# A change to a kernel

A Trainium2 kernel in Tile for eight cores. Each change is traced through the code before it is run; then its result is given, and at the end why.

## The inputs

From the reference program:

~~~python
kernel_name = 'mk_prb_d1_jaxref_r8_c0c512'
~~~

The reference program's inputs, by name, type and shape, before any split over the cores:

~~~text
L0_attn_hidden_states: bfloat16 [2, 512, 512]
L0_attn_qkv_w: bfloat16 [12288, 512]
L0_attn_out_w: bfloat16 [512, 4096]
L0_attn_gate_w: bfloat16 [4096, 512]
L0_attn_norm_w: bfloat16 [4096]
L0_ffn_W_base: bfloat16 [512, 512]
L0_ffn_b_base: bfloat16 [512]
L0_ffn_W_router: bfloat16 [8, 512]
L0_ffn_A: bfloat16 [8, 16, 512]
L0_ffn_B: bfloat16 [8, 512, 16]
~~~

## The kernel

This version passes the check below.

~~~python
import ml_dtypes
import numpy as np
from contextlib import ExitStack
import concourse.bass as bass
from concourse import mybir
F32 = mybir.dt.float32
BF16 = mybir.dt.bfloat16
AF = mybir.ActivationFunctionType
ALU = mybir.AluOpType
GROUPS = [list(range(8))]
ALL = ("core_a", "core_b", "hbm")
PIECES = [
    (0, (0, 1, 2, 3), 0, 512),
    (1, (0,), 0, 512),
    (1, (1,), 0, 512),
    (1, (2,), 0, 512),
    (1, (3,), 0, 256),
    (1, (3,), 256, 512),
]
ZP = [(0, (0, 1, 2, 3)), (1, (0, 1))]
def input_shard_spec():
    return {
        "L0_attn_qkv_w": (ALL, None),
        "L0_attn_gate_w": (ALL, None),
        "L0_attn_out_w": (None, ALL),
        "L0_attn_norm_w": (ALL,),
    }
def _slopes():
    h = np.arange(32, dtype=np.float64) + 1.0
    base = 1.0 / 2.0 ** (8.0 / 32)
    factor = 1.0 - 1 / (31 + 1e-05) + 1e-05
    return (base**h) * factor
def _decay_table():
    d = np.arange(256)[None, :] - np.arange(128)[:, None]
    e = np.exp(-_slopes()[None, :, None] * np.maximum(d, 0)[:, None, :]) * (d >= 0)[:, None, :]
    e = np.concatenate([e, e[:, :, 0:128]], axis=2)
    e = e.reshape(128, 8, 4, 384).transpose(1, 0, 2, 3)
    return np.ascontiguousarray(e).astype(ml_dtypes.bfloat16)
def _chunk_table():
    sl = _slopes().reshape(8, 1, 4, 1)
    qd = np.exp(-sl * (np.arange(256) + 1.0))
    qd = np.broadcast_to(qd, (8, 128, 4, 256)).reshape(8, 128, 1024)
    m = 128 * np.arange(2)[None, None, :, None] + np.arange(128)[None, :, None, None]
    kd = np.exp(-sl.reshape(8, 1, 1, 4) * (255.0 - m)).reshape(8, 128, 8)
    return np.concatenate([qd, kd], axis=2).astype(ml_dtypes.bfloat16)
def kernel(tc, ins, outs):
    nc = tc.nc
    x = ins["L0_attn_hidden_states"]
    qkv_w, gate_w = ins["L0_attn_qkv_w"], ins["L0_attn_gate_w"]
    out_w, norm_w = ins["L0_attn_out_w"], ins["L0_attn_norm_w"]
    W_base, b_base = ins["L0_ffn_W_base"], ins["L0_ffn_b_base"]
    W_router, A, B = ins["L0_ffn_W_router"], ins["L0_ffn_A"], ins["L0_ffn_B"]
    out = outs[0]
    decay_dram = nc.inline_tensor(_decay_table(), name="decay")
    chunk_dram = nc.inline_tensor(_chunk_table(), name="chunk")
    rp = np.arange(128) % 16
    sel_np = np.zeros((128, 4, 128), ml_dtypes.bfloat16)
    for j in range(4):
        sel_np[np.arange(128), j, 64 + 16 * j + rp] = 1.0
    selx_np = np.zeros((128, 4, 128), ml_dtypes.bfloat16)
    for c in range(4):
        selx_np[np.arange(128), c, 16 * c + rp] = 1.0
        selx_np[np.arange(128), c, 64 + 16 * c + rp] = 1.0
    sel_np = np.concatenate([sel_np[:, 0:2], selx_np], axis=1)
    sel_dram = nc.inline_tensor(sel_np.reshape(128, 768), name="selmat")
    with ExitStack() as ctx:
        cst = ctx.enter_context(tc.tile_pool(name="cst", bufs=1))
        wk = ctx.enter_context(tc.tile_pool(name="wk", bufs=2))
        ps = ctx.enter_context(
            tc.tile_pool(name="ps", bufs=2, space=bass.MemoryType.PSUM)
        )
        ctx.enter_context(tc.manual_schedule())
        BUFS = {"proj": 3, "sc": 2, "at": 2, "misc": 1}
        def psum(shape, dt, tag, name):
            return ps.tile(shape, dt, name=name, tag=tag, bufs=BUFS[tag])
        xt = [cst.tile([128, 512], BF16, name=f"xt{i}") for i in range(4)]
        xt2 = [cst.tile([128, 2, 512], BF16, name=f"xu{i}") for i in range(2)]
        W = cst.tile([128, 4, 4, 384], BF16, name="W")
        gT = cst.tile([128, 4, 512], BF16, name="gT")
        owT = cst.tile([128, 4, 512], BF16, name="owT")
        wbT = cst.tile([128, 4, 512], BF16, name="wbT")
        AT = cst.tile([128, 4, 144], BF16, name="AT")
        T = cst.tile([128, 4, 384], BF16, name="T")
        QK = cst.tile([128, 1032], BF16, name="QK")
        nc.sync.dma_start(out=xt[0][:], in_=x[0, 0:128, :])
        tiny = cst.tile([128, 1], F32, name="tiny")
        warm = cst.tile([128, 512], BF16, name="warm")
        nc.vector.memset(tiny[:], 0.0)
        nc.vector.memset(warm[:], 1.0)
        for j in range(1, 4):
            nc.scalar.dma_start(out=xt[j][:], in_=x[0, 128 * j : 128 * j + 128, :])
        nc.scalar.activation(tiny[:], tiny[:], AF.Silu)
        pid = nc.sync.partition_id()
        for h in range(4):
            nc.sync.dma_start_transpose(W[:, :, h], qkv_w[384 * h : 384 * h + 384, :])
        xo = cst.tile([128, 512], BF16, name="xo")
        sel = cst.tile([128, 6, 128], BF16, name="sel")
        nw = cst.tile([128, 4], BF16, name="nw")
        bb = cst.tile([128, 512], BF16, name="bb")
        wr = cst.tile([16, 512], BF16, name="wr")
        bn = cst.tile([128, 4, 8, 16], BF16, name="bn")
        BT = cst.tile([128, 4, 128], BF16, name="BT")
        def own_loads():
            for b in range(2):
                nc.sync.dma_start(
                    out=xo[64 * b : 64 * b + 64, :],
                    in_=x[b].rearrange("(j s p) c -> s j p c", j=4, s=8)[
                        bass.ds(pid, 1)
                    ].rearrange("s j p c -> (s j) p c"),
                )
        def mid_loads():
            for i in range(2):
                nc.sync.dma_start(
                    out=xt2[i][:],
                    in_=x[1, 256 * i : 256 * i + 256, :].rearrange("(t p) c -> p t c", p=128),
                )
            nc.sync.dma_start(
                out=T[:],
                in_=decay_dram[bass.ds(pid, 1)].rearrange("o p h c -> (o p) h c"),
            )
            own_loads()
            with nc.allow_non_contiguous_dma(reason="small"):
                nc.sync.dma_start(out=nw[:], in_=norm_w[:].rearrange("(h p) -> p h", p=128))
            nc.sync.dma_start_transpose(gT[:], gate_w[:, :])
            nc.sync.dma_start_transpose(owT[:], out_w[:, :])
            nc.sync.dma_start(
                out=QK[:], in_=chunk_dram[bass.ds(pid, 1)].rearrange("o p c -> (o p) c")
            )
        def bn_loads():
            with nc.allow_non_contiguous_dma(reason="small"):
                for ob in range(4):
                    nc.gpsimd.dma_start(
                        out=bn[:, ob],
                        in_=B[:, 128 * ob : 128 * ob + 128, :].rearrange("e p r -> p e r"),
                    )
        def late_loads():
            nc.gpsimd.memset(wr[:], 0.0)
            nc.gpsimd.dma_start(out=wr[0:8, :], in_=W_router[:, :])
            nc.sync.dma_start(
                out=sel[:], in_=sel_dram[:, :].rearrange("p (a m) -> p a m", a=6)
            )
            with nc.allow_non_contiguous_dma(reason="small"):
                nc.sync.dma_start(
                    out=bb[:],
                    in_=b_base[:].rearrange("(o c) -> o c", o=1).broadcast_to([128, 512]),
                )
            nc.sync.dma_start_transpose(AT[:, :, 0:128], A[:, :, :].rearrange("e r d -> (e r) d"))
            nc.sync.dma_start_transpose(AT[:, :, 128:144], wr[:])
            nc.sync.dma_start_transpose(wbT[:], W_base[:, :])
            nc.sync.dma_start_transpose(BT[:], bn[:].rearrange("p o e r -> p (o e r)"))
        ident = cst.tile([128, 128], BF16, name="ident")
        nc.gpsimd.affine_select(
            out=ident[:], in_=warm[:, 0:128], pattern=[[-1, 128]],
            compare_op=ALU.is_equal, fill=0.0, base=0, channel_multiplier=1,
        )
        mhalf = cst.tile([128, 1], F32, name="mhalf")
        nc.vector.memset(mhalf[:], -0.5)
        pwm = psum([128, 512], F32, "misc", "pwarm")
        NW = 8
        for i in range(NW):
            nc.tensor.matmul(
                pwm[:], warm[:, 0:128], warm[:], start=(i == 0), stop=(i == NW - 1)
            )
        xnT = [cst.tile([128, 4, 512], BF16, name=f"xnT{b}") for b in range(2)]
        xoT = cst.tile([128, 4, 128], BF16, name="xoT")
        def ln_stats(t):
            st = wk.tile([128, 6], F32, name="st", bufs=9)
            mv = wk.tile([128, 2], F32, name="mv", bufs=9)
            nc.vector.bn_stats(st[:], t)
            nc.vector.bn_aggr(mv[:], st[:])
            return mv
        def ln_rstd(mv):
            rs = wk.tile([128, 1], F32, name="rs", bufs=9)
            ve = wk.tile([128, 1], F32, name="ve", bufs=9)
            nc.vector.tensor_scalar(ve[:], mv[:, 1:2], 1e-5, None, op0=ALU.add)
            nc.gpsimd.tensor_tensor(rs[:], ve[:], mhalf[:], op=ALU.pow)
            return mv, rs
        def ln_norm(t, mr):
            mv, rs = mr
            xn = wk.tile([128, 512], BF16, name="xn", bufs=9)
            nc.vector.tensor_scalar(
                xn[:], t, mv[:, 0:1], rs[:], op0=ALU.subtract, op1=ALU.mult
            )
            return xn
        def transp(xn, t):
            for a in range(2):
                pt = psum([128, 2, 128], BF16, "sc", "pt")
                for k in range(2):
                    c = 128 * (2 * a + k)
                    nc.tensor.transpose(pt[:, k], xn[:, c : c + 128], ident[:])
                nc.scalar.copy(xnT[0][:, 2 * a : 2 * a + 2, t : t + 128], pt[:])
        q, v, s_ = {}, {}, {}
        tg = [cst.tile([128, 4, 512], F32, name=f"tg{b}") for b in range(2)]
        def proj_T(b, lhs, dest, func, scale):
            p = psum([128, 512], F32, "proj", "pp")
            for k in range(4):
                nc.tensor.matmul(
                    p[:], lhs(k), xnT[b][:, k], start=(k == 0), stop=(k == 3)
                )
            nc.scalar.activation(dest, p[:], func, scale=scale)
        def proj_v(b, j):
            p = psum([128, 4, 128], F32, "proj", "pv")
            for k in range(4):
                nc.tensor.matmul(
                    p[:], xnT[b][:, k, 128 * j : 128 * j + 128],
                    W[:, k, :, 256:384],
                    start=(k == 0), stop=(k == 3),
                )
            r = cst.tile([128, 4, 128], BF16, name=f"v{b}{j}")
            nc.scalar.activation(r[:], p[:], AF.Silu)
            v[b, j] = r
        KT = {
            (b, i): cst.tile([128, 2, 2, 256], BF16, name=f"K{b}{i}")
            for b in range(2) for i in range(2)
        }
        def kk(b, h, t):
            return KT[b, h // 2][:, t // 256, h % 2, t % 256 : t % 256 + 128]
        def silu_qk(b, h, o, p):
            if o == 0:
                q[b, h] = cst.tile([128, 512], BF16, name=f"q{b}{h}")
                nc.scalar.activation(q[b, h][:], p[:], AF.Silu)
            else:
                nc.scalar.activation(
                    KT[b, h // 2][:, :, h % 2], p[:].rearrange("p (a c) -> p a c", a=2), AF.Silu
                )
        def half_mm(p, h, o, t, w):
            for k in range(4):
                nc.tensor.matmul(
                    p, W[:, k, h, o : o + 128], xnT[0][:, k, t : t + w],
                    start=(k == 0), stop=(k == 3),
                )
        def half_out(p, h, o, c):
            if o == 0:
                if c == 0:
                    q[0, h] = cst.tile([128, 512], BF16, name=f"q0{h}")
                nc.scalar.activation(q[0, h][:, 256 * c : 256 * c + 256], p[:], AF.Silu)
            else:
                nc.scalar.activation(KT[0, h // 2][:, c, h % 2], p[:], AF.Silu)
        def proj_half(h, o, c):
            p = psum([128, 256], F32, "proj", "ph")
            half_mm(p[:], h, o, 256 * c, 256)
            half_out(p, h, o, c)
        def v_head(p, j, h):
            for k in range(4):
                nc.tensor.matmul(
                    p[:, h], xnT[0][:, k, 128 * j : 128 * j + 128], W[:, k, h, 256:384],
                    start=(k == 0), stop=(k == 3),
                )
        def proj_qk(b, h, o):
            p = psum([128, 512], F32, "proj", "pp")
            for k in range(4):
                nc.tensor.matmul(
                    p[:], W[:, k, h, o : o + 128], xnT[b][:, k], start=(k == 0), stop=(k == 3)
                )
            silu_qk(b, h, o, p)
        def proj_q(b, h):
            proj_qk(b, h, 0)
            q_dec(b, h)
        def proj_k(b, h):
            proj_qk(b, h, 128)
        def proj_g(b, h):
            proj_T(
                b, lambda k: gT[:, k, 128 * h : 128 * h + 128], tg[b][:, h], AF.Tanh, 0.5
            )
        def score(b, h, *chunks):
            for c in chunks:
                p = psum([128, 384], F32, "sc", "psc")
                t = 256 * c
                nc.tensor.matmul(
                    p[:, 0:256], kk(b, h, t), q[b, h][:, t : t + 256],
                    start=True, stop=True,
                )
                nc.tensor.matmul(
                    p[:, 256:384], kk(b, h, t + 128),
                    q[b, h][:, t + 128 : t + 256], start=True, stop=True,
                )
                s = wk.tile([128, 384], BF16, name=f"s{c}", tag=f"s{c}", bufs=8)
                nc.vector.tensor_tensor(s[:], p[:], T[:, h], op=ALU.mult)
                s_[b, c, h] = s
        kt, vd, qd, KV = {}, {}, {}, {}
        def k_tok(b, i):
            kt[b, i] = cst.tile([128, 4, 128], BF16, name=f"kt{b}{i}")
            nc.sync.dma_start_transpose(
                kt[b, i][:], KT[b, i][:, 0].rearrange("p h c -> p (h c)")
            )
        def q_dec(b, h):
            qd[b, h] = cst.tile([128, 256], BF16, name=f"qd{b}{h}")
            nc.gpsimd.tensor_tensor(
                qd[b, h][:], q[b, h][:, 256:512], QK[:, 256 * h : 256 * h + 256], op=ALU.mult
            )
        def v_dec(b, j):
            vd[b, j] = cst.tile([128, 4, 128], BF16, name=f"vd{b}{j}")
            nc.gpsimd.tensor_tensor(
                vd[b, j][:], v[b, j][:],
                QK[:, 1024 + 4 * j : 1028 + 4 * j]
                .rearrange("p (h o) -> p h o", o=1)
                .broadcast_to([128, 4, 128]),
                op=ALU.mult,
            )
        def state(b):
            p = psum([128, 4, 128], F32, "proj", "pkv")
            for h in range(4):
                for j in range(2):
                    nc.tensor.matmul(
                        p[:, h], kt[b, h // 2][:, 2 * (h % 2) + j], vd[b, j][:, h], start=(j == 0), stop=(j == 1)
                    )
            KV[b] = cst.tile([128, 4, 128], BF16, name=f"KV{b}")
            nc.scalar.copy(KV[b][:], p[:])
        y, sq, pa_ = {}, {}, {}
        def av(b, i, tag="at", hs=(0, 1, 2, 3)):
            n = len(hs)
            pa = psum([128, n, 128], F32, tag, "pa")
            for h in hs:
                c = i // 2
                ops = [(v[b, 2 * c][:, h], s_[b, c, h][:, 128 * (i % 2) : 128 * (i % 2) + 128])]
                if i % 2:
                    ops.append((v[b, i][:, h], s_[b, c, h][:, 256:384]))
                if c:
                    r = 128 * (i % 2)
                    ops.append((KV[b][:, h], qd[b, h][:, r : r + 128]))
                for m, (lt, rh) in enumerate(ops):
                    nc.tensor.matmul(
                        pa[:, h - hs[0]], lt, rh, start=(m == 0), stop=(m == len(ops) - 1)
                    )
            if hs[0] == 0:
                y[b, i] = wk.tile([128, 4, 128], BF16, name="y", bufs=4)
                sq[b, i] = wk.tile([128, 4, 128], BF16, name="sq", bufs=4)
            hr = slice(hs[0], hs[0] + n)
            nc.vector.scalar_tensor_tensor(
                y[b, i][:, hr], tg[b][:, hr, 128 * i : 128 * i + 128], 1.0, pa[:],
                op0=ALU.add, op1=ALU.mult,
            )
            pa_[b, i, hs[0]] = pa, hr
        pq_ = {}
        def square(b, i, h0=0):
            pa, hr = pa_[b, i, h0]
            nc.scalar.activation(sq[b, i][:, hr], pa[:], AF.Square)
        sa = {}
        def sumh(b, i):
            hf = wk.tile([128, 2, 128], BF16, name="hf", bufs=4)
            nc.vector.tensor_tensor(hf[:], sq[b, i][:, 0:2], sq[b, i][:, 2:4], op=ALU.add)
            sa[b, i] = hf
        def ssq(b, i):
            if i == 0:
                pq_[b] = psum([128, 4], F32, "misc", "pq")
            src = sa.get((b, i))
            n = 4 if src is None else 2
            if src is None:
                src = sq[b, i]
            for h in range(n):
                nc.tensor.matmul(
                    pq_[b][:, i : i + 1], src[:, h], warm[:, 0:1],
                    start=(h == 0), stop=(h == n - 1),
                )
        ow2 = cst.tile([128, 4, 512], BF16, name="ow2")
        nwf = cst.tile([128, 4], F32, name="nwf")
        def prep_ow():
            nc.vector.tensor_scalar(nwf[:], nw[:], 32.0, None, op0=ALU.mult)
            for h in range(4):
                nc.vector.tensor_scalar(
                    ow2[:, h], owT[:, h], nwf[:, h : h + 1], None, op0=ALU.mult
                )
        NE = range(len(PIECES))
        SH = [[128, len(js), hi - lo] for _, js, lo, hi in PIECES]
        po = [cst.tile(SH[e], BF16, name=f"po{e}") for e in NE]
        rc = [cst.tile(SH[e], BF16, name=f"rc{e}") if e else None for e in NE]
        rd = cst.tile([64, 512], BF16, name="rd")
        ev = [cst.tile(SH[e], BF16, name=f"ev{e}") for e in NE]
        zs = [cst.tile([128, len(js)], F32, name=f"zs{z}") for z, (_, js) in enumerate(ZP)]
        zrows = [slice(64 * b + 16 * js[0], 64 * b + 16 * js[-1] + 16) for b, js in ZP]
        zrt = [cst.tile([128, 8], F32, name=f"zr{z}") for z in range(len(ZP))]
        zr = [zrt[z][zrows[z], :] for z in range(len(ZP))]
        def outproj(b, j, c0=0, c1=512, tag="proj", eng="act"):
            for e, (pb, js, lo, hi) in enumerate(PIECES):
                if pb == b and j in js and lo <= c0 and c1 <= hi:
                    break
            p = psum([128, c1 - c0], F32, tag, "po")
            for h in range(4):
                nc.tensor.matmul(
                    p[:], y[b, j][:, h], ow2[:, h, c0:c1], start=(h == 0), stop=(h == 3)
                )
            dst = po[e][:, js.index(j), c0 - lo : c1 - lo]
            if eng == "act":
                nc.scalar.copy(dst, p[:])
            else:
                nc.vector.tensor_copy(dst, p[:])
        base = cst.tile([128, 512], F32, name="base")
        F = {}
        def ffn_b():
            ph = psum([128, 136], F32, "proj", "phl")
            for k in range(4):
                nc.tensor.matmul(ph[:], xoT[:, k], AT[:, k, 0:136], start=(k == 0), stop=(k == 3))
            lg = wk.tile([128, 8], F32, name="lg")
            hh = wk.tile([128, 128], F32, name="hh")
            nc.vector.tensor_copy(lg[:], ph[:, 128:136])
            nc.vector.tensor_copy(hh[:], ph[:, 0:128])
            mx = wk.tile([128, 8], F32, name="mx")
            ix = wk.tile([128, 8], mybir.dt.uint32, name="ix")
            nc.vector.max(out=mx[:], in_=lg[:])
            nc.vector.max_index(out=ix[:], in_max=mx[:], in_values=lg[:])
            ixf = wk.tile([128, 2], F32, name="ixf")
            nc.vector.tensor_copy(ixf[:], ix[:, 0:2])
            df = wk.tile([128, 1], F32, name="df")
            nc.vector.tensor_tensor(df[:], mx[:, 0:1], mx[:, 1:2], op=ALU.subtract)
            th = wk.tile([128, 1], F32, name="th")
            nc.scalar.activation(th[:], df[:], AF.Tanh, scale=0.5)
            io8 = wk.tile([128, 8], F32, name="io8")
            nc.gpsimd.iota(
                io8[:], pattern=[[1, 8]], base=0, channel_multiplier=0,
                allow_small_or_imprecise_dtypes=True,
            )
            xb = wk.tile([128, 512], F32, name="xb")
            nc.gpsimd.tensor_tensor(xb[:], xo[:], bb[:], op=ALU.add)
            F.update(th=th, io8=io8, xb=xb, hh=hh, ixf=ixf)
        def ffn_c():
            w12 = wk.tile([128, 2], F32, name="w12")
            nc.vector.tensor_scalar(w12[:, 0:1], F["th"][:], 1.0, None, op0=ALU.add)
            nc.vector.tensor_scalar(
                w12[:, 1:2], F["th"][:], -1.0, 1.0, op0=ALU.mult, op1=ALU.add
            )
            cb = wk.tile([128, 2, 8], F32, name="cb")
            for i in range(2):
                nc.vector.tensor_scalar(
                    cb[:, i], F["io8"][:], F["ixf"][:, i : i + 1], w12[:, i : i + 1],
                    op0=ALU.is_equal, op1=ALU.mult,
                )
            cmb = wk.tile([128, 8], F32, name="cmb")
            nc.vector.tensor_tensor(cmb[:], cb[:, 0], cb[:, 1], op=ALU.add)
            hw = wk.tile([128, 8, 16], BF16, name="hw")
            nc.vector.tensor_tensor(
                hw[:], F["hh"][:].rearrange("p (e r) -> p e r", e=8),
                cmb[:].rearrange("p (e o) -> p e o", o=1).broadcast_to([128, 8, 16]),
                op=ALU.mult,
            )
            F["hw"] = hw
        def ffn_d():
            pw = psum([128, 128], BF16, "proj", "pw")
            nc.tensor.transpose(pw[:], F["hw"][:].rearrange("p e r -> p (e r)"), ident[:])
            hwT = wk.tile([128, 128], BF16, name="hwT")
            nc.vector.tensor_copy(hwT[:], pw[:])
            pf = psum([128, 512], F32, "proj", "pf")
            for k in range(4):
                nc.tensor.matmul(pf[:], xoT[:, k], wbT[:, k], start=(k == 0), stop=False)
            nc.tensor.matmul(pf[:], hwT[:], BT[:].rearrange("p o c -> p (o c)"), start=False, stop=True)
            nc.vector.tensor_tensor(base[:], pf[:], F["xb"][:], op=ALU.add)
        rr = [cst.tile([128, 1], F32, name=f"rr{b}") for b in range(2)]
        def z_send(z):
            b, js = ZP[z]
            nc.vector.tensor_scalar(
                zs[z][:], pq_[b][:, js[0] : js[-1] + 1], 4096 * 1e-5 / 8, None, op0=ALU.add
            )
            s = SEMS.pop(0)
            inc = cc.remote_dma_broadcast_einops(
                zr[z], zs[z][:], remote_sem=s,
                rearrange="R (S p) j -> S (j p) R", sizes={"p": 16},
            )
            cc.wait_inc(s, inc, acquire=[zr[z]])
        def z_finish(z):
            b, js = ZP[z]
            o = zrows[z]
            ms = wk.tile([128, 1], F32, name="ms")
            nc.vector.tensor_reduce(
                ms[o, :], zr[z], axis=mybir.AxisListType.X, op=ALU.add
            )
            nc.gpsimd.tensor_tensor(rr[b][o, :], ms[o, :], mhalf[o, :], op=ALU.pow)
        zx = cst.tile([128, 2, 4], F32, name="zx")
        zxr = cst.tile([128, 8], F32, name="zxr")
        rrx = cst.tile([128, 1], F32, name="rrx")
        XR = {3: slice(0, 64), 4: slice(64, 128), 5: slice(64, 128)}
        bxt = [cst.tile([128, n, 128 // n], F32, name=f"bx{n}") for n in (1, 2)]
        bx = {3: bxt[0][:, 0], 4: bxt[1][:, 0], 5: bxt[1][:, 1]}
        rx = {
            e: cst.tile([128, (PIECES[e][3] - PIECES[e][2]) // 4], BF16, name=f"rx{e}")
            for e in (3, 4, 5)
        }
        def base_x(n):
            o = 64 * (n - 1)
            r = 96 + 16 * (n - 1)
            for c in range(4):
                nc.sync.dma_start(
                    out=bxt[n - 1][o + 16 * c : o + 16 * c + 16],
                    in_=base[r : r + 16, :].rearrange("p (n c f) -> p n c f", n=n, c=4)[:, :, c],
                )
        def zx_send():
            nc.vector.tensor_scalar(
                zx[:],
                pq_[1][:, 2:4].rearrange("p (j o) -> p j o", o=1).broadcast_to([128, 2, 4]),
                4096 * 1e-5 / 8, None, op0=ALU.add,
            )
            s = SEMS.pop(0)
            inc = cc.remote_dma_broadcast_einops(
                zxr[:], zx[:].rearrange("p j c -> p (j c)"), remote_sem=s,
                rearrange="R (S p) j -> S (j p) R", sizes={"p": 16},
            )
            cc.wait_inc(s, inc, acquire=[zxr[:]])
        def zx_finish():
            ms = wk.tile([128, 1], F32, name="msx")
            nc.vector.tensor_reduce(ms[:], zxr[:], axis=mybir.AxisListType.X, op=ALU.add)
            nc.gpsimd.tensor_tensor(rrx[:], ms[:], mhalf[:], op=ALU.pow)
        def reduce_x(e, tag):
            b, js, c0, c1 = PIECES[e]
            w = (c1 - c0) // 4
            pr = psum([128, w], F32, tag, "prx")
            for c in range(4):
                nc.tensor.matmul(
                    pr[:], sel[:, 2 + c], rc[e][:, 0, w * c : w * c + w],
                    start=(c == 0), stop=(c == 3),
                )
            o = XR[e]
            nc.vector.scalar_tensor_tensor(
                rx[e][o, :], pr[o, :], rrx[o, :], bx[e][o], op0=ALU.mult, op1=ALU.add
            )
        def gather_x(e, eng):
            s = SEMS.pop(0)
            dst = ev[e][:, 0].rearrange("p (c f) -> p c f", c=4)
            inc = cc.remote_dma_broadcast_einops(
                dst, rx[e][XR[e], :], remote_sem=s,
                repeat="R (c p) f -> S (R p) c f", sizes={"p": 16},
            )
            cc.wait_inc(s, inc, acquire=[dst])
            store(e, eng)
        def a2a(e):
            s = SEMS.pop(0)
            inc = cc.remote_dma_broadcast_einops(
                rc[e][:], po[e][:], remote_sem=s,
                rearrange="R (S p) j c -> S (R p) j c", sizes={"p": 16},
            )
            cc.wait_inc(s, inc, acquire=[rc[e][:]])
        res = [cst.tile([128, SH[e][2]], BF16, name=f"res{e}") for e in NE]
        def reduce(e, tag="sc"):
            b, js, c0, c1 = PIECES[e]
            pr = psum([128, c1 - c0], F32, tag, "pr")
            nc.tensor.matmul(pr[:], sel[:, js[0]], rc[e][:, 0], start=True, stop=True)
            lo = 64 * b + 32 * (js[0] // 2)
            o = slice(lo, lo + 32)
            nc.vector.scalar_tensor_tensor(
                res[e][o, :], pr[o, :], rr[b][o, 0:1], base[o, c0:c1],
                op0=ALU.mult, op1=ALU.add,
            )
        def scatter0():
            s = SEMS.pop(0)
            inc = cc.remote_dma_broadcast_einops(
                rd[:], po[0][:], remote_sem=s, op=ALU.add,
                reduce="R (S p) j c -> S (j p) c", sizes={"p": 16},
            )
            cc.wait_inc(s, inc, acquire=[rd[:]], acquire_for_writing=[po[0][:]])
        def reduce0():
            nc.vector.scalar_tensor_tensor(
                res[0][0:64, :], rd[:], rr[0][0:64, 0:1], base[0:64, :],
                op0=ALU.mult, op1=ALU.add,
            )
        def gather(e, eng=None):
            b, js, c0, c1 = PIECES[e]
            r0 = 64 * b + 16 * js[0]
            s = SEMS.pop(0)
            inc = cc.remote_dma_broadcast_einops(
                ev[e][:], res[e][r0 : r0 + 16 * len(js), :], remote_sem=s,
                repeat="R (j p) c -> S (R p) j c", sizes={"p": 16},
            )
            cc.wait_inc(s, inc, acquire=[ev[e][:]])
            if eng is not False:
                store(e, eng)
        def store(e, eng=None):
            b, js, c0, c1 = PIECES[e]
            (eng or nc.sync).dma_start(
                out=out[b, 128 * js[0] : 128 * js[-1] + 128, c0:c1].rearrange(
                    "(j q) c -> q j c", q=128
                ),
                in_=ev[e][:],
            )
        mv = [ln_stats(xt[0][:])]
        rs0 = ln_rstd(mv[0])
        mv.append(ln_stats(xt[1][:]))
        transp(ln_norm(xt[0][:], rs0), 0)
        rs1 = ln_rstd(mv[1])
        pv = [psum([128, 4, 128], F32, "at", "pv") for _ in range(2)]
        p0 = [psum([128, 256], F32, "proj", "ph") for _ in range(2)]
        def first(j, ks):
            t = slice(128 * j, 128 * j + 128)
            for k in ks:
                for o in (0, 128):
                    nc.tensor.matmul(
                        p0[o // 128][:, t], W[:, k, 0, o : o + 128], xnT[0][:, k, t],
                        start=(k == 0), stop=(k == 3),
                    )
                nc.tensor.matmul(
                    pv[j][:, 0], xnT[0][:, k, t], W[:, k, 0, 256:384],
                    start=(k == 0), stop=(k == 3),
                )
        first(0, (0, 1))
        transp(ln_norm(xt[1][:], rs1), 128)
        first(0, (2, 3))
        rs23 = []
        for j in (2, 3):
            mv.append(ln_stats(xt[j][:]))
            rs23.append(ln_rstd(mv[j]))
        for j in (2, 3):
            nc.sync.dma_start_transpose(
                xnT[0][:, :, 128 * j : 128 * j + 128], ln_norm(xt[j][:], rs23[j - 2])[:]
            )
        mid_loads()
        first(1, range(4))
        for o in (0, 128):
            half_out(p0[o // 128], 0, o, 0)
        for h in range(1, 4):
            proj_half(h, 0, 0)
            proj_half(h, 128, 0)
            for j in range(2):
                v_head(pv[j], j, h)
        for j in range(2):
            v[0, j] = cst.tile([128, 4, 128], BF16, name=f"v0{j}")
            nc.scalar.activation(v[0, j][:], pv[j][:], AF.Silu)
        k_tok(0, 0)
        k_tok(0, 1)
        XB = [xt2[0][:, 0], xt2[0][:, 1], xt2[1][:, 0], xt2[1][:, 1]]
        mst = [wk.tile([128, 6], F32, name="st", bufs=9) for _ in XB]
        mmv = [wk.tile([128, 2], F32, name="mv", bufs=9) for _ in XB]
        m = {}
        def b1_stage(i, a):
            if a == 0:
                nc.vector.bn_stats(mst[i][:], XB[i])
            elif a == 1:
                nc.vector.bn_aggr(mmv[i][:], mst[i][:])
            elif a == 2:
                m[i] = ln_rstd(mmv[i])
            else:
                nc.sync.dma_start_transpose(
                    xnT[1][:, :, 128 * i : 128 * i + 128], ln_norm(XB[i], m[i])[:]
                )
        for i, a in ((0, 0), (1, 0), (0, 1), (1, 1), (0, 2), (1, 2), (2, 0), (3, 0)):
            b1_stage(i, a)
        proj_half(0, 0, 1)
        proj_half(0, 128, 1)
        for i, a in ((2, 1), (0, 3), (3, 1), (1, 3), (2, 2), (3, 2)):
            b1_stage(i, a)
        for h in range(1, 3):
            proj_half(h, 0, 1)
            proj_half(h, 128, 1)
        score(0, 0, 0)
        b1_stage(2, 3)
        proj_half(3, 0, 1)
        proj_half(3, 128, 1)
        score(0, 1, 0)
        b1_stage(3, 3)
        proj_v(0, 2)
        score(0, 2, 0)
        mo = ln_rstd(ln_stats(xo[:]))
        for j in range(2):
            v_dec(0, j)
        for h in range(4):
            q_dec(0, h)
        bn_loads()
        proj_v(0, 3)
        score(0, 3, 0)
        nc.sync.dma_start_transpose(xoT[:], ln_norm(xo[:], mo)[:])
        late_loads()
        proj_g(0, 0)
        score(0, 0, 1)
        proj_g(0, 1)
        score(0, 1, 1)
        prep_ow()
        proj_g(0, 2)
        score(0, 2, 1)
        proj_g(0, 3)
        av(0, 0)
        av(0, 1)
        score(0, 3, 1)
        state(0)
        square(0, 0)
        square(0, 1)
        outproj(0, 0)
        outproj(0, 1)
        sumh(0, 0)
        sumh(0, 1)
        proj_k(1, 0)
        ssq(0, 0)
        ssq(0, 1)
        proj_k(1, 1)
        k_tok(1, 0)
        av(0, 2)
        square(0, 2)
        proj_k(1, 2)
        av(0, 3)
        square(0, 3)
        proj_k(1, 3)
        k_tok(1, 1)
        sumh(0, 2)
        outproj(0, 2)
        ssq(0, 2)
        sumh(0, 3)
        proj_q(1, 0)
        outproj(0, 3)
        ssq(0, 3)
        proj_q(1, 1)
        score(1, 0, 0)
        seen = cst.tile([1, 8], BF16, name="seen")
        for i, t in enumerate((wbT, BT, xoT, AT, owT, xnT[1], kt[0, 1], kt[1, 1])):
            nc.gpsimd.tensor_copy(seen[:, i : i + 1], t[0:1, 0, 0:1])
        with tc.collective(
            replica_groups=GROUPS, shared_outs=[rd[:], zr[0]], shared_ins=[po[0][:]], sems=2
        ) as cc:
            SEMS = list(cc.sems)
            z_send(0)
            scatter0()
            proj_q(1, 2)
            score(1, 0, 1)
            score(1, 1, 0)
            proj_q(1, 3)
            score(1, 1, 1)
            ffn_b()
            score(1, 2, 0)
            proj_v(1, 0)
            v_dec(1, 0)
            score(1, 2, 1)
            z_finish(0)
            ffn_c()
            proj_v(1, 1)
            v_dec(1, 1)
            score(1, 3, 0)
            proj_g(1, 0)
            score(1, 3, 1)
            ffn_d()
            proj_g(1, 1)
            state(1)
        with tc.collective(
            replica_groups=GROUPS,
            shared_outs=[t[:] for t in rc[1:] + ev + [zxr]] + zr[1:],
            sems=len(ZP) + 2 * len(PIECES) - 1,
        ) as cc:
            SEMS = list(cc.sems)
            reduce0()
            gather(0)
            base_x(1)
            base_x(2)
            proj_g(1, 2)
            proj_g(1, 3)
            av(1, 0)
            av(1, 1)
            square(1, 0)
            square(1, 1)
            proj_v(1, 2)
            outproj(1, 0)
            sumh(1, 0)
            ssq(1, 0)
            ssq(1, 1)
            z_send(1)
            a2a(1)
            proj_v(1, 3)
            z_finish(1)
            av(1, 2)
            square(1, 2)
            outproj(1, 1)
            a2a(2)
            reduce(1, "at")
            gather(1)
            av(1, 3, "sc", (0, 1))
            square(1, 3, 0)
            av(1, 3, "sc", (2, 3))
            square(1, 3, 2)
            outproj(1, 2, 0, 256)
            outproj(1, 2, 256, 512)
            ssq(1, 2)
            ssq(1, 3)
            zx_send()
            a2a(3)
            reduce(2, "at")
            outproj(1, 3, 0, 256)
            a2a(4)
            outproj(1, 3, 256, 512)
            zx_finish()
            a2a(5)
            gather(2, nc.scalar)
            for e in (3, 4, 5):
                reduce_x(e, "at" if e == 5 else "sc")
                gather_x(e, nc.scalar if e == 3 else nc.sync)
~~~

## The check

Each version is built for the chip and then run in the instruction-level simulator with its race detector on. The run must end, and the outputs must be finite and agree with the reference within bounds. A version can fail by a data race, a semaphore race, a deadlock, NaN or inf, wrong values, a read of memory that it has not written, or a refusal by the build. The simulator fills memory that was never written with NaN and refuses most reads of bytes that still belong to an earlier tile. Tile gives a tile its slot at its first write; tiles of one tag take their slots in the order in which the code first writes them, while other ready work may be reordered; a deadlock over slots is found when the kernel is built.

## Change 1, to the kernel above

~~~diff
--- before.py
+++ after.py
@@ -30,19 +30,17 @@
     base = 1.0 / 2.0 ** (8.0 / 32)
     factor = 1.0 - 1 / (31 + 1e-05) + 1e-05
     return (base**h) * factor
-def _decay_table():
-    d = np.arange(256)[None, :] - np.arange(128)[:, None]
-    e = np.exp(-_slopes()[None, :, None] * np.maximum(d, 0)[:, None, :]) * (d >= 0)[:, None, :]
-    e = np.concatenate([e, e[:, :, 0:128]], axis=2)
-    e = e.reshape(128, 8, 4, 384).transpose(1, 0, 2, 3)
-    return np.ascontiguousarray(e).astype(ml_dtypes.bfloat16)
-def _chunk_table():
+def _tables():
     sl = _slopes().reshape(8, 1, 4, 1)
-    qd = np.exp(-sl * (np.arange(256) + 1.0))
-    qd = np.broadcast_to(qd, (8, 128, 4, 256)).reshape(8, 128, 1024)
-    m = 128 * np.arange(2)[None, None, :, None] + np.arange(128)[None, :, None, None]
-    kd = np.exp(-sl.reshape(8, 1, 1, 4) * (255.0 - m)).reshape(8, 128, 8)
-    return np.concatenate([qd, kd], axis=2).astype(ml_dtypes.bfloat16)
+    t = np.arange(128)
+    d = (t[None, :] - t[:, None])[None, :, None, :]
+    dm = (np.exp(-sl * np.maximum(d, 0)) * (d >= 0)).reshape(8, 128, 512)
+    qd = np.broadcast_to(np.exp(-sl * (t + 1.0)), (8, 128, 4, 128)).reshape(8, 128, 512)
+    kd = np.exp(-sl[..., 0] * (127.0 - t)[None, :, None])
+    kl = np.concatenate([kd, np.broadcast_to(np.exp(-sl[..., 0] * 128.0), (8, 128, 4))], axis=2)
+    hi = kl.astype(ml_dtypes.bfloat16)
+    lo = kl - hi.astype(np.float64)
+    return np.concatenate([dm, qd, hi.astype(np.float64), lo], axis=2).astype(ml_dtypes.bfloat16)
 def kernel(tc, ins, outs):
     nc = tc.nc
     x = ins["L0_attn_hidden_states"]
@@ -51,8 +49,7 @@
     W_base, b_base = ins["L0_ffn_W_base"], ins["L0_ffn_b_base"]
     W_router, A, B = ins["L0_ffn_W_router"], ins["L0_ffn_A"], ins["L0_ffn_B"]
     out = outs[0]
-    decay_dram = nc.inline_tensor(_decay_table(), name="decay")
-    chunk_dram = nc.inline_tensor(_chunk_table(), name="chunk")
+    table_dram = nc.inline_tensor(_tables(), name="table")
     rp = np.arange(128) % 16
     sel_np = np.zeros((128, 4, 128), ml_dtypes.bfloat16)
     for j in range(4):
@@ -80,8 +77,8 @@
         owT = cst.tile([128, 4, 512], BF16, name="owT")
         wbT = cst.tile([128, 4, 512], BF16, name="wbT")
         AT = cst.tile([128, 4, 144], BF16, name="AT")
-        T = cst.tile([128, 4, 384], BF16, name="T")
-        QK = cst.tile([128, 1032], BF16, name="QK")
+        TQ = cst.tile([128, 1040], BF16, name="TQ")
+        kl = cst.tile([128, 8], F32, name="kl")
         nc.sync.dma_start(out=xt[0][:], in_=x[0, 0:128, :])
         tiny = cst.tile([128, 1], F32, name="tiny")
         warm = cst.tile([128, 512], BF16, name="warm")
@@ -115,17 +112,13 @@
                     in_=x[1, 256 * i : 256 * i + 256, :].rearrange("(t p) c -> p t c", p=128),
                 )
             nc.sync.dma_start(
-                out=T[:],
-                in_=decay_dram[bass.ds(pid, 1)].rearrange("o p h c -> (o p) h c"),
+                out=TQ[:], in_=table_dram[bass.ds(pid, 1)].rearrange("o p c -> (o p) c")
             )
             own_loads()
             with nc.allow_non_contiguous_dma(reason="small"):
                 nc.sync.dma_start(out=nw[:], in_=norm_w[:].rearrange("(h p) -> p h", p=128))
             nc.sync.dma_start_transpose(gT[:], gate_w[:, :])
             nc.sync.dma_start_transpose(owT[:], out_w[:, :])
-            nc.sync.dma_start(
-                out=QK[:], in_=chunk_dram[bass.ds(pid, 1)].rearrange("o p c -> (o p) c")
-            )
         def bn_loads():
             with nc.allow_non_contiguous_dma(reason="small"):
                 for ob in range(4):
@@ -210,18 +203,18 @@
             nc.scalar.activation(r[:], p[:], AF.Silu)
             v[b, j] = r
         KT = {
-            (b, i): cst.tile([128, 2, 2, 256], BF16, name=f"K{b}{i}")
+            (b, i): cst.tile([128, 4, 2, 128], BF16, name=f"K{b}{i}")
             for b in range(2) for i in range(2)
         }
         def kk(b, h, t):
-            return KT[b, h // 2][:, t // 256, h % 2, t % 256 : t % 256 + 128]
+            return KT[b, h // 2][:, t, h % 2]
         def silu_qk(b, h, o, p):
             if o == 0:
                 q[b, h] = cst.tile([128, 512], BF16, name=f"q{b}{h}")
                 nc.scalar.activation(q[b, h][:], p[:], AF.Silu)
             else:
                 nc.scalar.activation(
-                    KT[b, h // 2][:, :, h % 2], p[:].rearrange("p (a c) -> p a c", a=2), AF.Silu
+                    KT[b, h // 2][:, :, h % 2], p[:].rearrange("p (a c) -> p a c", a=4), AF.Silu
                 )
         def half_mm(p, h, o, t, w):
             for k in range(4):
@@ -235,7 +228,10 @@
                     q[0, h] = cst.tile([128, 512], BF16, name=f"q0{h}")
                 nc.scalar.activation(q[0, h][:, 256 * c : 256 * c + 256], p[:], AF.Silu)
             else:
-                nc.scalar.activation(KT[0, h // 2][:, c, h % 2], p[:], AF.Silu)
+                nc.scalar.activation(
+                    KT[0, h // 2][:, 2 * c : 2 * c + 2, h % 2],
+                    p[:].rearrange("p (a c) -> p a c", a=2), AF.Silu,
+                )
         def proj_half(h, o, c):
             p = psum([128, 256], F32, "proj", "ph")
             half_mm(p[:], h, o, 256 * c, 256)
@@ -262,62 +258,75 @@
             proj_T(
                 b, lambda k: gT[:, k, 128 * h : 128 * h + 128], tg[b][:, h], AF.Tanh, 0.5
             )
-        def score(b, h, *chunks):
-            for c in chunks:
-                p = psum([128, 384], F32, "sc", "psc")
-                t = 256 * c
-                nc.tensor.matmul(
-                    p[:, 0:256], kk(b, h, t), q[b, h][:, t : t + 256],
+        def score(b, h):
+            p = psum([128, 4, 128], F32, "sc", "psc")
+            for t in range(4):
+                nc.tensor.matmul(
+                    p[:, t], kk(b, h, t), q[b, h][:, 128 * t : 128 * t + 128],
                     start=True, stop=True,
                 )
-                nc.tensor.matmul(
-                    p[:, 256:384], kk(b, h, t + 128),
-                    q[b, h][:, t + 128 : t + 256], start=True, stop=True,
-                )
-                s = wk.tile([128, 384], BF16, name=f"s{c}", tag=f"s{c}", bufs=8)
-                nc.vector.tensor_tensor(s[:], p[:], T[:, h], op=ALU.mult)
-                s_[b, c, h] = s
+            s = wk.tile([128, 4, 128], BF16, name="s", bufs=8)
+            nc.vector.tensor_tensor(
+                s[:], p[:],
+                TQ[:, 128 * h : 128 * h + 128]
+                .rearrange("p (o c) -> p o c", o=1)
+                .broadcast_to([128, 4, 128]),
+                op=ALU.mult,
+            )
+            s_[b, h] = s
         kt, vd, qd, KV = {}, {}, {}, {}
         def k_tok(b, i):
-            kt[b, i] = cst.tile([128, 4, 128], BF16, name=f"kt{b}{i}")
+            kt[b, i] = cst.tile([128, 6, 128], BF16, name=f"kt{b}{i}")
             nc.sync.dma_start_transpose(
-                kt[b, i][:], KT[b, i][:, 0].rearrange("p h c -> p (h c)")
+                kt[b, i][:], KT[b, i][:, 0:3].rearrange("p t h c -> p (t h c)")
             )
         def q_dec(b, h):
-            qd[b, h] = cst.tile([128, 256], BF16, name=f"qd{b}{h}")
+            qd[b, h] = cst.tile([128, 3, 128], BF16, name=f"qd{b}{h}")
             nc.gpsimd.tensor_tensor(
-                qd[b, h][:], q[b, h][:, 256:512], QK[:, 256 * h : 256 * h + 256], op=ALU.mult
-            )
-        def v_dec(b, j):
+                qd[b, h][:],
+                q[b, h][:, 128:512].rearrange("p (t c) -> p t c", t=3),
+                TQ[:, 512 + 128 * h : 640 + 128 * h]
+                .rearrange("p (o c) -> p o c", o=1)
+                .broadcast_to([128, 3, 128]),
+                op=ALU.mult,
+            )
+        def v_dec(b, j, eng="dve"):
             vd[b, j] = cst.tile([128, 4, 128], BF16, name=f"vd{b}{j}")
-            nc.gpsimd.tensor_tensor(
-                vd[b, j][:], v[b, j][:],
-                QK[:, 1024 + 4 * j : 1028 + 4 * j]
-                .rearrange("p (h o) -> p h o", o=1)
-                .broadcast_to([128, 4, 128]),
-                op=ALU.mult,
-            )
-        def state(b):
+            if eng == "pool":
+                nc.gpsimd.tensor_tensor(
+                    vd[b, j][:], v[b, j][:],
+                    kl[:, 0:4].rearrange("p (h o) -> p h o", o=1).broadcast_to([128, 4, 128]),
+                    op=ALU.mult,
+                )
+                return
+            for h in range(4):
+                nc.vector.tensor_scalar(
+                    vd[b, j][:, h], v[b, j][:, h], kl[:, h : h + 1], None, op0=ALU.mult
+                )
+        def state(b, j):
             p = psum([128, 4, 128], F32, "proj", "pkv")
             for h in range(4):
-                for j in range(2):
-                    nc.tensor.matmul(
-                        p[:, h], kt[b, h // 2][:, 2 * (h % 2) + j], vd[b, j][:, h], start=(j == 0), stop=(j == 1)
-                    )
-            KV[b] = cst.tile([128, 4, 128], BF16, name=f"KV{b}")
-            nc.scalar.copy(KV[b][:], p[:])
+                nc.tensor.matmul(
+                    p[:, h], kt[b, h // 2][:, 2 * j + h % 2], vd[b, j][:, h],
+                    start=True, stop=True,
+                )
+            KV[b, j] = cst.tile([128, 4, 128], BF16, name=f"KV{b}{j}")
+            if j == 0:
+                nc.scalar.copy(KV[b, j][:], p[:])
+                return
+            for h in range(4):
+                nc.vector.scalar_tensor_tensor(
+                    KV[b, j][:, h], KV[b, j - 1][:, h], kl[:, 4 + h : 5 + h], p[:, h],
+                    op0=ALU.mult, op1=ALU.add,
+                )
         y, sq, pa_ = {}, {}, {}
         def av(b, i, tag="at", hs=(0, 1, 2, 3)):
             n = len(hs)
             pa = psum([128, n, 128], F32, tag, "pa")
             for h in hs:
-                c = i // 2
-                ops = [(v[b, 2 * c][:, h], s_[b, c, h][:, 128 * (i % 2) : 128 * (i % 2) + 128])]
-                if i % 2:
-                    ops.append((v[b, i][:, h], s_[b, c, h][:, 256:384]))
-                if c:
-                    r = 128 * (i % 2)
-                    ops.append((KV[b][:, h], qd[b, h][:, r : r + 128]))
+                ops = [(v[b, i][:, h], s_[b, h][:, i])]
+                if i:
+                    ops.append((KV[b, i - 1][:, h], qd[b, h][:, i - 1]))
                 for m, (lt, rh) in enumerate(ops):
                     nc.tensor.matmul(
                         pa[:, h - hs[0]], lt, rh, start=(m == 0), stop=(m == len(ops) - 1)
@@ -354,12 +363,8 @@
                 )
         ow2 = cst.tile([128, 4, 512], BF16, name="ow2")
         nwf = cst.tile([128, 4], F32, name="nwf")
-        def prep_ow():
-            nc.vector.tensor_scalar(nwf[:], nw[:], 32.0, None, op0=ALU.mult)
-            for h in range(4):
-                nc.vector.tensor_scalar(
-                    ow2[:, h], owT[:, h], nwf[:, h : h + 1], None, op0=ALU.mult
-                )
+        def prep_ow(h):
+            nc.scalar.activation(ow2[:, h], owT[:, h], AF.Copy, scale=nwf[:, h : h + 1])
         NE = range(len(PIECES))
         SH = [[128, len(js), hi - lo] for _, js, lo, hi in PIECES]
         po = [cst.tile(SH[e], BF16, name=f"po{e}") for e in NE]
@@ -610,12 +615,10 @@
         for j in range(2):
             v[0, j] = cst.tile([128, 4, 128], BF16, name=f"v0{j}")
             nc.scalar.activation(v[0, j][:], pv[j][:], AF.Silu)
-        k_tok(0, 0)
-        k_tok(0, 1)
         XB = [xt2[0][:, 0], xt2[0][:, 1], xt2[1][:, 0], xt2[1][:, 1]]
         mst = [wk.tile([128, 6], F32, name="st", bufs=9) for _ in XB]
         mmv = [wk.tile([128, 2], F32, name="mv", bufs=9) for _ in XB]
-        m = {}
+        m, bxn = {}, {}
         def b1_stage(i, a):
             if a == 0:
                 nc.vector.bn_stats(mst[i][:], XB[i])
@@ -624,48 +627,57 @@
             elif a == 2:
                 m[i] = ln_rstd(mmv[i])
             else:
-                nc.sync.dma_start_transpose(
-                    xnT[1][:, :, 128 * i : 128 * i + 128], ln_norm(XB[i], m[i])[:]
-                )
+                bxn[i] = ln_norm(XB[i], m[i])
+        def b1_transp(i):
+            nc.sync.dma_start_transpose(xnT[1][:, :, 128 * i : 128 * i + 128], bxn[i][:])
         for i, a in ((0, 0), (1, 0), (0, 1), (1, 1), (0, 2), (1, 2), (2, 0), (3, 0)):
             b1_stage(i, a)
         proj_half(0, 0, 1)
         proj_half(0, 128, 1)
         for i, a in ((2, 1), (0, 3), (3, 1), (1, 3), (2, 2), (3, 2)):
             b1_stage(i, a)
-        for h in range(1, 3):
-            proj_half(h, 0, 1)
-            proj_half(h, 128, 1)
-        score(0, 0, 0)
+        nc.vector.tensor_tensor(kl[:], TQ[:, 1024:1032], TQ[:, 1032:1040], op=ALU.add)
+        for j in range(2):
+            v_dec(0, j, "pool")
+        proj_half(1, 0, 1)
+        proj_half(1, 128, 1)
+        score(0, 0)
+        proj_half(2, 0, 1)
+        proj_half(2, 128, 1)
         b1_stage(2, 3)
+        score(0, 1)
+        b1_stage(3, 3)
+        k_tok(0, 0)
         proj_half(3, 0, 1)
         proj_half(3, 128, 1)
-        score(0, 1, 0)
-        b1_stage(3, 3)
+        k_tok(0, 1)
+        for i in range(4):
+            b1_transp(i)
         proj_v(0, 2)
-        score(0, 2, 0)
+        score(0, 2)
         mo = ln_rstd(ln_stats(xo[:]))
-        for j in range(2):
-            v_dec(0, j)
         for h in range(4):
             q_dec(0, h)
         bn_loads()
         proj_v(0, 3)
-        score(0, 3, 0)
+        score(0, 3)
+        v_dec(0, 2)
+        nc.vector.tensor_scalar(nwf[:], nw[:], 32.0, None, op0=ALU.mult)
         nc.sync.dma_start_transpose(xoT[:], ln_norm(xo[:], mo)[:])
         late_loads()
         proj_g(0, 0)
-        score(0, 0, 1)
+        prep_ow(0)
         proj_g(0, 1)
-        score(0, 1, 1)
-        prep_ow()
+        prep_ow(1)
+        state(0, 0)
         proj_g(0, 2)
-        score(0, 2, 1)
+        prep_ow(2)
+        state(0, 1)
         proj_g(0, 3)
         av(0, 0)
+        prep_ow(3)
         av(0, 1)
-        score(0, 3, 1)
-        state(0)
+        state(0, 2)
         square(0, 0)
         square(0, 1)
         outproj(0, 0)
@@ -692,7 +704,7 @@
         outproj(0, 3)
         ssq(0, 3)
         proj_q(1, 1)
-        score(1, 0, 0)
+        score(1, 0)
         seen = cst.tile([1, 8], BF16, name="seen")
         for i, t in enumerate((wbT, BT, xoT, AT, owT, xnT[1], kt[0, 1], kt[1, 1])):
             nc.gpsimd.tensor_copy(seen[:, i : i + 1], t[0:1, 0, 0:1])
@@ -703,25 +715,22 @@
             z_send(0)
             scatter0()
             proj_q(1, 2)
-            score(1, 0, 1)
-            score(1, 1, 0)
+            score(1, 1)
             proj_q(1, 3)
-            score(1, 1, 1)
             ffn_b()
-            score(1, 2, 0)
+            score(1, 2)
             proj_v(1, 0)
             v_dec(1, 0)
-            score(1, 2, 1)
             z_finish(0)
+            score(1, 3)
             ffn_c()
             proj_v(1, 1)
             v_dec(1, 1)
-            score(1, 3, 0)
             proj_g(1, 0)
-            score(1, 3, 1)
+            state(1, 0)
             ffn_d()
             proj_g(1, 1)
-            state(1)
+            state(1, 1)
         with tc.collective(
             replica_groups=GROUPS,
             shared_outs=[t[:] for t in rc[1:] + ev + [zxr]] + zr[1:],
@@ -739,6 +748,7 @@
             square(1, 0)
             square(1, 1)
             proj_v(1, 2)
+            v_dec(1, 2)
             outproj(1, 0)
             sumh(1, 0)
             ssq(1, 0)
@@ -747,6 +757,7 @@
             a2a(1)
             proj_v(1, 3)
             z_finish(1)
+            state(1, 2)
             av(1, 2)
             square(1, 2)
             outproj(1, 1)
~~~

### Trace

1. Hunks in order.
- Tables: `_tables()` replaces `_decay_table` and `_chunk_table`; the result should be (8, 128, 1040).
- `T` and `QK` become `TQ` [128,1040] BF16 and `kl` [128,8] F32, with one load in `mid_loads`.
- `KT` becomes [128,4,2,128]; `kk`, `silu_qk` and `half_out` are re-indexed.
- `score` uses one "sc" bank for four blocks. Tags `s0` and `s1` become tag `s`, 8 slots.
- `k_tok` has 6 blocks, `q_dec` 3, and `v_dec` gets two engine paths. `state(b, j)` keeps a running state, and `av` takes at most two matmuls per head.
- `prep_ow(h)` moves to ScalarE.
- The schedule moves: `k_tok(0,*)` and the batch-1 transposes are later, and `state` and `v_dec` are spread out, two of them in the second collective.

2. Table shapes. `sl` is (8,1,4,1) and `d` is (1,128,1,128), so `dm` is (8,128,4,128), which reshapes to 512 columns. Partition is key m, column is query n, value exp(-s(n-m)) for n>=m. `qd` broadcasts (8,1,4,128) to 512 columns. `sl[..., 0]` is (8,1,4), so `kd` is (8,128,4), and with the 128-step decay `kl` has 8 columns. `hi` and `lo` are 8 each: 512+512+8+8 = 1040, the width of `TQ`. Slices 1024:1032 and 1032:1040 are hi and lo; their sum goes to the fp32 `kl`. For the steepest slope exp(-128s) underflows to 0, which is finite.

3. Does the recurrence still compute the same attention? For chunk j the local state is the sum over m of exp(-s(127-m)) k v, from `kl[:, 0:4]`. The running one is `KV[b, j - 1]` times `kl[:, 4 + h]`, exp(-128s), plus `p[:, h]`. A query n in chunk i multiplies state i-1 by exp(-s(n+1)): key m of chunk i-1 gets exp(-s(n+128-m)), the true distance. `q_dec` covers tokens 128 to 511, so `qd[b, h][:, i - 1]` is chunk i. For i=0 there is only the local term; for i=3, `KV[b,2]` and `qd` block 2. The algebra holds.

4. Layout of `KT` and `kt`. `half_out` with c=1 writes blocks 2:4 of parity h%2, from a 256-column PSUM tile viewed a=2. `silu_qk` writes four blocks with a=4. `kk(b,h,t)` is now called with t from 0 to 3, matching its new index. `KT[b, i][:, 0:3]` is contiguous, 768 columns, transposed into six blocks ordered 2t+h; `state` reads `2 * j + h % 2`, at most 5. Token partitions contract with `vd`, giving dk by dv, which `av` uses as stationary against `qd`. Consistent.

5. Are all writers ahead of the moved reads? `k_tok(0, 0)` needs both halves of keys 0 and 1: the second halves come from `proj_half(0, 128, 1)` and `proj_half(1, 128, 1)`, both earlier. `k_tok(0, 1)` follows `proj_half(3, 128, 1)`. `k_tok(1, 0)` follows `proj_k(1, 1)`, and `k_tok(1, 1)` follows `proj_k(1, 3)`. `score(0, 0)` follows head 0's second halves; `score(0, 1)`, `(0, 2)` and `(0, 3)` follow theirs. `score(1, 3)` follows `proj_q(1, 3)`. `kl` is written before the first `v_dec`; `nwf` before `prep_ow(0)`; `prep_ow(3)` before `outproj(0, 0)`. No reader of old `T`, `QK` or `KV[b]` remains.

6. State order. Batch 0: `state(0, 0)` and `(0, 1)` precede `av(0, 0)`; `state(0, 2)` has `v_dec(0, 2)` after `proj_v(0, 2)` and precedes `av(0, 3)`. Batch 1: `state(1, 0)` and `(1, 1)` end the first collective; `v_dec(1, 2)` follows `proj_v(1, 2)`, and `state(1, 2)` precedes `av(1, 3)`. Every key exists when read.

7. PSUM. `score` fills 4 x 128 x 4 = 2048 bytes, one bank. Each matmul has `start=True, stop=True` on separate columns. The Trainium skill's PSUM page says `first_mm` clears bits, not data, over the bank, so completed neighbours survive. `state` has the same form. Tags remain 3+2+2+1 = 8 banks.

8. Could a slot cycle form? Each `psc` is read by its one multiply at once, and each `pkv` by its copy or four DVE operations before another three "proj" tiles are needed. On "at", `av(0, 0)` and `av(0, 1)` have both squares before `av(0, 2)`. Tag `s` has 4 heads x 2 batches = 8 tiles for 8 slots. Tag `xn` has 4+4+1 = 9 for 9, so holding `bxn[i]` until `b1_transp` needs no reuse. Sync waits for keys in `k_tok`, then issues transposes whose producers are earlier in the code. No wait points forward.

9. Operands. `scalar_tensor_tensor` in `state` has one PSUM tensor, one SBUF tensor and an SBUF [128,1] fp32 scalar. All start at partition 0, so the quadrant hazard does not arise. GpSimd touches only SBUF in `q_dec` and the pool `v_dec`; the latter mixes BF16 with a broadcast F32, and the Trainium skill states no ban for that pair. `AF.Copy` with `scale=nwf[:, h : h + 1]` uses a per-partition scale, which the ScalarE page allows as a pointer operand.

10. Transposes near remote sends. The moved transposes still sit before the collective, with the `seen` reads in place: `kt[0, 1]`, `kt[1, 1]` and `xnT[1]` remain three-dimensional. `seen` touches only block 0 of `xnT[1]`, but `proj_k(1, 0)` consumes all four blocks, and its result reaches `kt[1, 0]`, `q`-independent work and `kt[1, 1]` through PE order. The last chain is closed by the `kt[1, 1]` read, which waits on `proj_k(1, 3)`.

11. Second collective: could a core block another? The DVE part of `state(1, 2)` comes after `z_finish(1)`, which needs every core's `z_send(1)`; that send is earlier on each core and needs only chunks 0 and 1. No semaphore count changes.

12. Space: `T`/`QK` save about 3 KiB, `s` 4 KiB; `kt`, `qd` and `vd` add 2 KiB each, `KV` 4 KiB. Growth is about 3 KiB, so no sum is formed.

13. Weighing: no fault was found. The riskiest new access is the three-chunk `k_tok` read of `KT`, closed by the preceding `proj_half(3, 128, 1)`; next is the mixed-dtype pool multiply. The version is expected to pass.

Verdict before the run: it passes the check (chance of passing: 84 in 100).

### Result

The version passed the check.

## Why change 1 passed

A near version read memory that it had not written, or went out of bounds:

~~~text
concourse.bass_interp.WorkerFailure: Worker process crashed during simulation: 1 (exit code 1), 2 (exit code 1), 3 (exit code 1), 4 (exit code 1), 5 (exit code 1), 6 (exit code 1), 7 (exit code 1), 8 (exit code 1)
Worker 1 raised RuntimeError: Attempt to read data for sbuf tensor K00_158 (id: 35) accessed memory that's partially uninitialized
(The other workers' errors are in this exception's `raised`, and on stderr.)
~~~

From that version to this one:

~~~diff
--- before.py
+++ after.py
@@ -616,10 +616,8 @@
             v[0, j] = cst.tile([128, 4, 128], BF16, name=f"v0{j}")
             nc.scalar.activation(v[0, j][:], pv[j][:], AF.Silu)
-        k_tok(0, 0)
-        k_tok(0, 1)
         XB = [xt2[0][:, 0], xt2[0][:, 1], xt2[1][:, 0], xt2[1][:, 1]]
         mst = [wk.tile([128, 6], F32, name="st", bufs=9) for _ in XB]
         mmv = [wk.tile([128, 2], F32, name="mv", bufs=9) for _ in XB]
-        m = {}
+        m, bxn = {}, {}
         def b1_stage(i, a):
             if a == 0:
@@ -630,7 +628,7 @@
                 m[i] = ln_rstd(mmv[i])
             else:
-                nc.sync.dma_start_transpose(
-                    xnT[1][:, :, 128 * i : 128 * i + 128], ln_norm(XB[i], m[i])[:]
-                )
+                bxn[i] = ln_norm(XB[i], m[i])
+        def b1_transp(i):
+            nc.sync.dma_start_transpose(xnT[1][:, :, 128 * i : 128 * i + 128], bxn[i][:])
         for i, a in ((0, 0), (1, 0), (0, 1), (1, 1), (0, 2), (1, 2), (2, 0), (3, 0)):
             b1_stage(i, a)
@@ -650,6 +648,10 @@
         score(0, 1)
         b1_stage(3, 3)
+        k_tok(0, 0)
         proj_half(3, 0, 1)
         proj_half(3, 128, 1)
+        k_tok(0, 1)
+        for i in range(4):
+            b1_transp(i)
         proj_v(0, 2)
         score(0, 2)
~~~

The place most easily broken is the widened key transpose. `k_tok` used to read `KT[b, i][:, 0]`, the first 256 tokens. It now reads `KT[b, i][:, 0:3]`, three 128-token blocks. `half_out` with c=0 writes blocks 0 and 1 (`2 * c : 2 * c + 2`); block 2 is written only with c=1. So the transpose must follow both second-half key projections of its head pair.

In this version `k_tok(0, 0)` comes after `proj_half(0, 128, 1)` and `proj_half(1, 128, 1)`, and `k_tok(0, 1)` after `proj_half(2, 128, 1)` and `proj_half(3, 128, 1)`.

The near version called both right after the first value tiles, when only c=0 had run. Its message says `K00_158` "accessed memory that's partially uninitialized": `KT[0, 0]`, blocks 0 and 1 written and block 2 not. The message names the tensor but not the reader. The code does: besides `k_tok(0, 0)`, only `score` reads `KT[0, 0]`, through `kk`, and in both versions `score(0, 0)` and `score(0, 1)` follow the second-half key projections of their heads. The rule comes from the check as stated: a version can fail by a read of memory that it has not written.

In the kernel before the change the early call was sound, because its read stopped at the first 256 tokens, which c=0 had fully written. Moving the batch-1 transposes into `b1_transp` is not needed to explain the message.

The trace in hindsight. Step 5 decided it, listing the second-half projections ahead of each `k_tok`; step 4 gave the 0:3 range.

Step 13 is false for K00: "closed by the preceding `proj_half(3, 128, 1)`" fits only `k_tok(0, 1)`. For `k_tok(0, 0)` that projection comes later, and heads 0 and 1 close it.

Recounted and right: table width 1040, transpose 768 columns, 8 PSUM banks, 8 `s` slots, 9 `xn` slots, growth about 3 KiB.

Step 9's mixed-dtype Pool multiply rested on no stated rule; the pass shows that build and simulator accept it. Step 10 shows only part of the transpose ordering: `seen` has no entry for `kt[1, 0]`. The pass raises no complaint there and settles nothing for the chip, not run.

To carry over. When a change widens the range that a transpose or copy reads, list which call writes each added block and check that the read's place in the code is after the last of them, for every tile it is called on.
